# A change to a kernel

A Trainium2 kernel in raw Bass. Each change is traced through the code before it is run; then its result is given, and at the end why.

## The inputs

The reference program's inputs, by name, type and shape:

~~~text
x: float32 [8, 256, 256]
ctx_1024: float32 [8, 77, 256]
L0_attn_Wq: float32 [256, 16, 64]
L0_attn_Wkv_down: float32 [256, 64]
L0_attn_Wk_up: float32 [64, 16, 64]
L0_attn_Wv_up: float32 [64, 16, 64]
L0_attn_Wout: float32 [16, 64, 256]
L0_xattn_q_w: float32 [256, 256]
L0_xattn_q_b: float32 [256]
L0_xattn_kv_w: float32 [512, 256]
L0_xattn_kv_b: float32 [512]
L0_xattn_qn_w: float32 [16]
L0_xattn_qn_b: float32 [16]
L0_xattn_kn_w: float32 [16]
L0_xattn_kn_b: float32 [16]
L0_xattn_out_w: float32 [256, 256]
L0_xattn_out_b: float32 [256]
L0_ffn_gate_w: float32 [8, 256]
L0_ffn_w_gate: float32 [8, 1024, 256]
L0_ffn_w_up: float32 [8, 1024, 256]
L0_ffn_w_down: float32 [8, 256, 1024]
L1_attn_wq: float32 [256, 1024]
L1_attn_wk: float32 [256, 1024]
L1_attn_wv: float32 [256, 1024]
L1_attn_wo: float32 [1024, 256]
L1_attn_rel_emb: float32 [32, 16]
L1_xattn_Wq: float32 [256, 256]
L1_xattn_Wkv: float32 [512, 256]
L1_xattn_Wout: float32 [256, 256]
L1_xattn_bout: float32 [256]
L1_ffn_norm1_w: float32 [256]
L1_ffn_norm2_w: float32 [256]
L1_ffn_wq: float32 [256, 256]
L1_ffn_wk: float32 [256, 256]
L1_ffn_wv: float32 [256, 256]
L1_ffn_wo: float32 [256, 256]
L1_ffn_router_w: float32 [256, 8]
L1_ffn_sh_gate: float32 [256, 512]
L1_ffn_sh_up: float32 [256, 512]
L1_ffn_sh_down: float32 [512, 256]
L1_ffn_e_gate: float32 [8, 256, 512]
L1_ffn_e_up: float32 [8, 256, 512]
L1_ffn_e_down: float32 [8, 512, 256]
~~~

## The kernel

This version passes the check below. Parts that the changes do not touch are left out, as marked.

~~~python
from collections import namedtuple
from contextlib import ExitStack
from functools import partial
import concourse.bass as bass
from concourse import mybir
F32 = mybir.dt.float32
F32R = mybir.dt.float32r
BF16 = mybir.dt.bfloat16
I32 = mybir.dt.int32
U32 = mybir.dt.uint32
ALU = mybir.AluOpType
ACT = mybir.ActivationFunctionType
# ... lines 13 to 45 left out
        self.eng, self.sem, self.before, self.n = eng, sem, before, 0
# ... lines 47 to 81 left out
def context_stage(nc, name, kind, consts, x_in, x_out, w, gate_w=None, aff=None, follow=None):
# ... lines 83 to 88 left out
    NF = 2
# ... lines 90 to 95 left out
    with ExitStack() as ctx:
        def sb(n, shape, dt=F32):
            return ctx.enter_context(nc.sbuf_tensor(f"{name}_{n}", shape, dt))
# ... lines 99 to 101 left out
        xT = sb("xT", [P, 2, KD, S], F32R)
# ... lines 103 to 167 left out
        psS4 = ctx.enter_context(nc.psum_tensor(f"{name}_psS", [P, 4, 512], F32))
        psK = ctx.enter_context(nc.psum_tensor(f"{name}_psK", [P, 2, 512], F32))
        psO = ctx.enter_context(nc.psum_tensor(f"{name}_psO", [P, 512], F32))
        psF = ctx.enter_context(nc.psum_tensor(f"{name}_psF", [P, 512], F32))
        psS, psT, ring = psS4[:, 0:2, :], psS4[:, 2, :], (psS4[:, 3, :], psF[:])
# ... lines 173 to 179 left out
        item_taken = [sem(f"item_taken{n}") for n in range(NF)]
# ... lines 181 to 196 left out
        if rope:
            FRONT = [(("xT",), 0), (("q", 0), 0), (("q", 1), 0), (("cT", 0), 0), (("cT", 1), 0), (("cT", 2), 0), (("k",), 0),
                     (("xT",), 1), (("qT",), 0), (("kT",), 0), (("q", 0), 1), (("q", 1), 1), (("k",), 1)]
            FIRST = {(("kT",), 0): 0, (("q", 0), 1): 1}
        else:
            FRONT = [(("cT", 0), 0), (("cT", 1), 0), (("cT", 2), 0), (("xT",), 0), (("kT", 0, 0), 0), (("qT", 0), 0),
                     (("kT", 1, 0), 0), (("v", 0), 0), (("qT", 1), 0)]
            FIRST = {(("qT", 0), 0): 0, (("kT", 1, 0), 0): 1}
# ... lines 205 to 231 left out
        ORDER = list(FRONT)
# ... lines 233 to 252 left out
        def wait_taken(eng, what, b):
            eng.wait_ge(item_taken[NUMBER[what, b] % NF], TAKEN[what, b])
        def bank(what, b):
            return ring[NUMBER[what, b] % NF]
        def gone(what, b):
            return item_taken[NUMBER[what, b] % NF]
# ... lines 259 to 283 left out
        if follow:
            rest = follow(ctx, sem, {
                "psS": psS4, "psK": psK, "psO": psO, "psF": psF, "all_keys": all_keys, "all_values": all_values, "cT": cT, "raw": raw,
# ... lines 287 to 419 left out
        def _(pe):
# ... lines 421 to 524 left out
            def turn_top(n):
                pe.wait_ge(s_max[0], n + 1)
                pe.wait_ge(s_max[1], n + 1)
                for t in range(TT):
                    last = pe.transpose(psT[:, t * P:(t + 1) * P], top[:, n % 2, t, :], ident[:])
                last.then_inc(top_ready, 1)
            def turn_values(o):
                pe.wait_ge(o_copied, o + 1)
                for r in range(2):
                    for t in range(TT):
                        at = slice(r * S + t * P, r * S + (t + 1) * P)
                        last = pe.transpose(psO[:, at], oE[:, at], ident[:])
                last.then_inc(o_turned, 1)
            def turn_back(o):
                pe.wait_ge(o_norm, o + 1)
                for t in range(TT):
                    last = pe.transpose(psO[:, S + t * P:S + (t + 1) * P],
# ... lines 542 to 588 left out
            def values(n):
# ... lines 590 to 597 left out
                for j in range(4):
                    last = pe.matmul(psO[32 * j:32 * j + 32, par * S:(par + 1) * S],
# ... lines 600 to 602 left out
            for what, b in FRONT:
                item(what, b, 6 if rope and what == ("qT",) else 0)
                if (what, b) in FIRST:
                    if not rope and FIRST[what, b]:
                        pe.wait_ge(o_in, 32)
                        keep_busy(psT, 3)
                    scores(0, FIRST[what, b])
            keep_busy(psT, 3)
# ... lines 611 to 643 left out
        def _(act):
# ... lines 645 to 714 left out
            def exponential(n, half):
                act.wait_ge(k_ready, 2 * n + half + 1)
                if half == 0 and n >= 2:
                    act.wait_ge(v_done, n - 1)
                act.activation(pT[0:CTX, n % 2, 2 * half:2 * half + 2, :], psK[0:CTX, :, 0:S], ACT.Exp).then_inc(p_exp, 1)
            def copy_values(o):
# ... lines 721 to 723 left out
                act.activation(oE[:], psO[:], ACT.Copy).then_inc(o_copied, 1)
            def out_high(o):
# ... lines 726 to 728 left out
                act.activation(oT[:, 0, o % 2, :], psO[:, S:2 * S], ACT.Copy).then_inc(o_high, 1)
# ... lines 730 to 736 left out
            if rope:
                take(("xT",), 0)
                high_qk(0)
                for what, b in FRONT[1:6]:
# ... lines 741 to 744 left out
                for what, b in FRONT[6:]:
                    take(what, b)
                high_o()
            else:
                for j in range(3):
                    take(*FRONT[j])
                high_qk(1)
                take(*FRONT[3])
                high_qk(0)
                high_v()
                for what, b in FRONT[4:]:
# ... lines 756 to 758 left out
            for n in range(N):
                st = n % NST
                exponential(n, 0)
# ... lines 762 to 770 left out
                exponential(n, 1)
# ... lines 772 to 792 left out
        def _(dve):
# ... lines 794 to 881 left out
            def shift(n):
# ... lines 883 to 886 left out
                dve.scalar_tensor_tensor(out=shifted[:, n % 2, :], in0=qs[:, b % 2, st // 2, :],
                                         scalar=others[:, st % 2:st % 2 + 1], in1=psT[:, 0:S],
                                         op0=ALU.mult, op1=ALU.add).then_inc(q_shifted, 1)
            def out_norm(o):
# ... lines 891 to 893 left out
                turned = [psO[:, r * S:(r + 1) * S].rearrange("p (t j e) -> p (t j) e", t=TT, j=4) for r in range(2)]
# ... lines 895 to 901 left out
            def out_low(o):
                dve.wait_ge(o_high, o + 1)
                dve.tensor_tensor(oT[:, 1, o % 2, :], psO[:, S:2 * S], oT[:, 0, o % 2, :], ALU.subtract).then_inc(o_low, 1)
# ... lines 905 to 1062 left out
def self_programs(nc, name, consts, x_in, x_out, w, extra_out, ctx, sems, prev):
# ... lines 1064 to 1069 left out
    def sb(n, shape, dt=F32):
        return ctx.enter_context(nc.sbuf_tensor(f"{name}_{n}", shape, dt))
# ... lines 1072 to 1075 left out
    xT = sb("xT", [P, 2, KD, S], F32R)
# ... lines 1077 to 1106 left out
    psS, psK, psO, psF = prev["psS"], prev["psK"], prev["psO"], prev["psF"]
# ... lines 1108 to 1111 left out
    item_ready, item_high, item_taken, v_taken = sem("item_ready"), sem("item_high"), sem("item_taken"), sem("v_taken")
# ... lines 1113 to 1123 left out
    FRONT = (("xT",), ("qk", 0), ("qk", 1), ("v",))
    FRONT_HOMES = {("xT",): psS[:, 0, :], ("qk", 0): psS[:, 1, :], ("qk", 1): psS[:, 2, :], ("v",): psS[:, 0, :]}
    PLAN = {(0, 0): ("xT",), (0, 1): ("qk", 0), (1, 1): ("qk", 1), (2, 1): ("out",), (3, 1): ("v",)}
    def slot(n, half):
        b, st = divmod(n, NST)
        what = PLAN.get((st, half))
        at = b - 1 if what == ("out",) else b + 1
        return [(what, at)] if what and 0 <= at < B else []
    ORDER = [(f, 0) for f in FRONT]
# ... lines 1133 to 1140 left out
    def wait_taken(eng, what, b):
        if what[0] == "v":
            eng.wait_ge(v_taken, b + 1)
        else:
            eng.wait_ge(item_taken, TAKEN[what, b])
    def bank(what, b):
        return FRONT_HOMES.get(what, psF[:]) if b == 0 else psF[:]
# ... lines 1148 to 1243 left out
    def tensor_program(pe):
# ... lines 1245 to 1250 left out
        def item(what, b):
            at = NUMBER[what, b]
            if b == 0 and what in FRONT_HOMES:
# ... lines 1254 to 1290 left out
        def turn_values(o):
            pe.wait_ge(o_copied, o + 1)
            for r in range(2):
                for t in range(TT):
                    last = pe.transpose(psO[:, r * S + t * P:r * S + (t + 1) * P],
                                        oE[:, r * S + t * P:r * S + (t + 1) * P], ident[:])
            last.then_inc(o_turned, 1)
        def turn_back(o):
            pe.wait_ge(o_norm, o + 1)
            for t in range(TT):
                last = pe.transpose(psO[:, S + t * P:S + (t + 1) * P],
# ... lines 1302 to 1354 left out
        def values(n):
# ... lines 1356 to 1363 left out
            for kt in range(TT):
                for j in range(4):
                    h2 = 4 * (st // 2) + j
                    last = pe.matmul(psO[32 * j:32 * j + 32, par * S:(par + 1) * S],
# ... lines 1368 to 1409 left out
    def scalar_program(act):
# ... lines 1411 to 1434 left out
        def exponential(n, half):
            act.wait_ge(k_ready, 2 * n + half + 1)
            if half == 0 and n >= 2:
                act.wait_ge(v_done, n - 1)
            act.activation(pT[:, n % 2, 2 * half:2 * half + 2, :], psK[:], ACT.Exp).then_inc(p_exp, 1)
        def copy_values(o):
# ... lines 1441 to 1443 left out
            act.activation(oE, psO[:], ACT.Copy).then_inc(o_copied, 1)
        def out_high(o):
# ... lines 1446 to 1448 left out
            act.activation(oT[:, 0, o % 2, :], psO[:, S:2 * S], ACT.Copy).then_inc(o_high, 1)
# ... lines 1450 to 1477 left out
        for n in range(N):
            b, st = divmod(n, NST)
            exponential(n, 0)
# ... lines 1481 to 1490 left out
            exponential(n, 1)
# ... lines 1492 to 1498 left out
    def vector_program(dve):
# ... lines 1500 to 1514 left out
        def take(what, b):
            ps = bank(what, b)
            if what[0] == "xT":
                dve.wait_ge(item_high, HIGHS[what, b] + 1)
                dve.tensor_tensor(xT[:, 1, :, :].rearrange("p c s -> p (c s)"), ps,
                                  xT[:, 0, :, :].rearrange("p c s -> p (c s)"), ALU.subtract).then_inc(item_taken, 1)
            elif what[0] == "qk":
# ... lines 1522 to 1525 left out
                dve.tensor_tensor(qkl[:, o, :, :].rearrange("p z s -> p (z s)"), ps,
                                  qkh[:, b % 2, o, :, :].rearrange("p z s -> p (z s)"), ALU.subtract).then_inc(item_taken, 1)
            elif what[0] == "out":
# ... lines 1529 to 1531 left out
                dve.tensor_tensor(y[:].rearrange("p t d -> p (t d)"), ps,
                                  xb[:, b % RX, :, :].rearrange("p t d -> p (t d)"), ALU.add).then_inc(item_taken, 1)
# ... lines 1534 to 1550 left out
        def out_norm(o):
# ... lines 1552 to 1554 left out
            turned = [psO[:, r * S:(r + 1) * S].rearrange("p (t j e) -> p (t j) e", t=TT, j=4) for r in range(2)]
# ... lines 1556 to 1562 left out
        def out_low(o):
            dve.wait_ge(o_high, o + 1)
            dve.tensor_tensor(oT[:, 1, o % 2, :], psO[:, S:2 * S], oT[:, 0, o % 2, :], ALU.subtract).then_inc(o_low, 1)
# ... lines 1566 to 1618 left out
def wide_stage(nc, name, kind, consts, x_in, x_out, w, held=None):
    ident, ident_bf, mask_bf = consts[:3]
    latent = kind == "latent"
# ... lines 1622 to 1628 left out
    RX = 4
    RP = 3
    with ExitStack() as ctx:
        def sb(n, shape, dt=F32):
            return ctx.enter_context(nc.sbuf_tensor(f"{name}_{n}", shape, dt))
        if not latent:
            split_life, wqk, wv, wo, sums_in = held
            ctx.callback(split_life.close)
            x_in = sums_in.rearrange("(b t p) d -> b p t d", t=TT, p=P)
        sem = Semaphores(nc, name)
        ctx.callback(sem.close)
        xb = sb("xb", [P, RX, TT, D])
        xT = sb("xT", [P, 2, KD, S], F32R)
        probs = sb("probs", [P, RP, 2, PW])
        nmx = sb("nmx", [P, RP, 2, TT])
        sums = sb("sums", [P, RP, 2, TT])
        rinv = sb("rinv", [P, RP, 2, TT])
        pT = sb("pT", [P, 2, 2, PW])
        oT = sb("oT", [P, 2, NP, S], F32R)
        if latent:
            wo = sb("wo", [P, 2, NP, D], F32R)
        y = sb("y", [P, TT, D])
        xn = sb("xn", [P, TT, D])
        stats = sb("stats", [P, TT, 6])
        mv = sb("mv", [P, TT, 2])
        rstd = sb("rstd", [P, TT])
        minus_half = sb("minus_half", [P, TT])
        sbias = sb("sbias", [P, 2, 2, PW])
        if latent:
            later = sb("later", [P, 2 * P])
            raw_q = sb("raw_q", [P, KD, H * HD])
            raw_k = sb("raw_k", [64, H * HD])
            raw_v = sb("raw_v", [64, H * HD])
            raw_o = sb("raw_o", [P, NP, D])
            raw_d = sb("raw_d", [P, KD, 64])
            wqT = sb("wqT", [P, NP, D])
            bk = sb("bk", [P, NP, P])
            bv = sb("bv", [P, NP, P])
            wq = sb("wq", [P, 2, KD, NP, P], F32R)
            wd = sb("wd", [P, 2, KD, P], F32R)
            qT = sb("qT", [P, 2, NP, S])
            latT = sb("latT", [P, 2, S])
            lat = sb("lat", [P, 2, TT, 64])
        else:
            qk = sb("qk", [P, 2, NP, 2, S])
            wqkv = {"q": wqk[:, :, 0, :, :], "k": wqk[:, :, 1, :, :], "v": wv}
            in_stats = sb("in_stats", [P, TT, 6])
            in_mv = sb("in_mv", [P, TT, 2])
            in_rstd = sb("in_rstd", [P, TT])
            in_shift = sb("in_shift", [P, TT])
            vs = sb("vs", [P, 2, TT, H * HD])
            flip = sb("flip", [P, P])
            bias_up = sb("bias_up", [P, 4, 3 * P])
            bias = sb("bias", [P, H, 3 * P])
            homes = [ap.rearrange("p (h k) -> p h k", k=3 * P) for ap in
                     (vs[:, 0, :, :].rearrange("p t d -> p (t d)")[:, 0:15 * P], bias_up[:].rearrange("p h k -> p (h k)"),
                      vs[:, 1, :, :].rearrange("p t d -> p (t d)")[:, 0:15 * P],
                      pT[:].rearrange("p a b c -> p (a b c)")[:, 0:6 * P])]
            loads, upside_down = [], []
            for home in homes:
                loads.append((len(upside_down), home))
                upside_down += [home[:, n, :] for n in range(home.shape[1])]
            load_of = [max(n for n, (first, _) in enumerate(loads) if first <= h) for h in range(H)]
        psS = ctx.enter_context(nc.psum_tensor(f"{name}_psS", [P, 4, 512], F32))
        psT = ctx.enter_context(nc.psum_tensor(f"{name}_psT", [P, 2, 512], F32))
        psO = ctx.enter_context(nc.psum_tensor(f"{name}_psO", [P, 512], F32))
        psF = ctx.enter_context(nc.psum_tensor(f"{name}_psF", [P, 512], F32))
        q_in, k_in, v_in, d_in, o_in = (sem(k + "_in") for k in "qkvdo")
        x_in_sem = [sem(f"x_in{n}") for n in range(RX)]
        pre_ready, pre_taken, pre_zeroed, pre_high = sem("pre_ready"), sem("pre_taken"), sem("pre_zeroed"), sem("pre_high")
        w_ready = sem("w_ready")
        in_step, in_asked, in_rooted, in_shifted, x_normed = (sem("in_" + k) for k in ("step", "asked", "rooted", "shifted", "normed"))
        bias_in, bias_made = [sem(f"bias_in{n}") for n in range(4)], sem("bias_made")
        item_ready, item_high, item_taken = sem("item_ready"), sem("item_high"), sem("item_taken")
        s_ready, s_max, p_exp = sem("s_ready"), sem("s_max"), sem("p_exp")
        r_ready, p_norm = sem("r_ready"), sem("p_norm")
        t_ready, t_taken = sem("t_ready"), sem("t_taken")
        o_ready, o_high, o_taken = sem("o_ready"), sem("o_high"), sem("o_taken")
        ln_step, rs_asked, rs_done, halves = sem("ln_step"), sem("rs_asked"), sem("rs_done"), sem("halves")
        x_ready, x_stored = sem("x_ready"), sem("x_stored")
# ... lines 1709 to 1717 stand in the diff
            FRONT = (("xT",), ("qk", 0), ("qk", 1), ("qk", 2), ("v", 0, 0), ("v", 1, 0), ("v", 0, 1))
            PLAN = {(0, 1): ("v", 1, 1), (1, 1): ("out",), (4, 1): ("xT",), (5, 1): ("v", 0, 0), (6, 1): ("v", 1, 0),
                    (7, 1): ("v", 0, 1)}
            for p in range(NP):
                PLAN[p, 0] = ("qk", (p + 3) % NP)
        def batch_of(p, half, b):
# ... lines 1724 to 1729 stand in the diff
        ORDER = [(f, 0) for f in FRONT]
        SLOTS = {}
        for b in range(B):
            for (p, half), what in sorted(PLAN.items()):
                at = batch_of(p, half, b)
                if 0 <= at < B:
                    SLOTS[b, p, half] = len(ORDER)
                    ORDER.append((what, at))
# ... lines 1738 to 1746 stand in the diff
        def bank(what, b):
            return FRONT_HOMES.get(what, psF[:]) if b == 0 else psF[:]
        @block.sync
        def _(sp):
            def load_x(b):
                sp.dma_start(xb[:, b % RX, :, :], x_in[b, :, :, :]).then_inc(x_in_sem[b % RX], 16)
            if latent:
                sp.dma_start(raw_q[:], w["Wq"].rearrange("(c p) h k -> p c (h k)", p=P)).then_inc(q_in, 16)
                sp.dma_start(raw_k[:], w["Wk_up"].rearrange("c h k -> c (h k)")).then_inc(k_in, 16)
                sp.dma_start(raw_v[:], w["Wv_up"].rearrange("c h k -> c (h k)")).then_inc(v_in, 16)
                sp.dma_start(raw_d[:], w["Wkv_down"].rearrange("(c p) k -> p c k", p=P)).then_inc(d_in, 16)
                load_x(0)
                sp.dma_start(raw_o[:], w["Wout"].rearrange("h k o -> (h k) o").rearrange("(c p) o -> p c o", p=P))\
                    .then_inc(o_in, 16)
            else:
                load_x(0)
                load_x(1)
                for n, (first, home) in enumerate(loads):
                    sp.dma_start(home, bass.AP(tensor=w["diag"].tensor, offset=first * 512,
                                               ap=[[1, P], [512, home.shape[1]], [1, 3 * P]])).then_inc(bias_in[n], 16)
            for b in range(1 if latent else 2, RX - 1):
                load_x(b)
            for b in range(B):
                sp.wait_ge(x_ready, b + 1)
                if b + RX - 1 < B:
                    load_x(b + RX - 1)
                sp.dma_start(x_out[b, :, :, :], xn[:]).then_inc(x_stored, 16)
                sp.wait_ge(x_stored, 16 * (b + 1))
        @block.gpsimd
        def _(pool):
            pool.memset(minus_half[:], -0.5).then_inc(halves, 1)
            if latent:
                pool.memset(bk[:], 0.0).then_inc(pre_zeroed, 1)
                pool.memset(bv[:], 0.0).then_inc(pre_zeroed, 1)
                pool.memset(later[:], 0.0).then_inc(halves, 1)
                pool.wait_ge(halves, 2)
                pool.affine_select(out=later[:, P:2 * P], in_=later[:, P:2 * P], compare_op=ALU.is_ge, fill=MASKED,
                                   base=0, pattern=[[-1, P]], channel_multiplier=1).then_inc(halves, 1)
            else:
                pool.memset(flip[:], 0.0).then_inc(halves, 1)
                pool.wait_ge(halves, 2)
                pool.affine_select(out=flip[:], in_=flip[:], compare_op=ALU.not_equal, fill=1.0, base=1 - P,
                                   pattern=[[1, P]], channel_multiplier=1).then_inc(pre_zeroed, 1)
            pool.wait_ge(halves, 3 if latent else 2)
            def root_input(b):
                pool.wait_ge(in_asked, b + 1)
                pool.tensor_tensor(in_rstd[:], in_rstd[:], minus_half[:], ALU.pow).then_inc(in_rooted, 1)
            if not latent:
                root_input(0)
            def normalize(g):
                pool.wait_ge(r_ready, g + 1)
                r = g % RP
                if latent:
                    for t in range(TT):
                        v = probs[:, r, :, P * t:P * t + KEYS[t]]
                        last = pool.tensor_tensor(v, v, bcast(rinv[:, r, :, t], 2, KEYS[t]), ALU.mult)
                else:
                    v = probs[:, r, :, :].rearrange("p h (t k) -> p (h t) k", t=TT)
                    last = pool.tensor_tensor(v, v, bcast(rinv[:, r, :, :].rearrange("p h t -> p (h t)"), 2, S), ALU.mult)
                last.then_inc(p_norm, 1)
            def root(b):
                pool.wait_ge(rs_asked, b + 1)
                pool.tensor_tensor(rstd[:], rstd[:], minus_half[:], ALU.pow).then_inc(rs_done, 1)
            normalize(0)
            for g in range(G):
                if g + 1 < G:
                    normalize(g + 1)
                if g % NP == 3 and g >= NP:
                    root(g // NP - 1)
                if not latent and g % NP == 1 and g // NP + 1 < B:
                    root_input(g // NP + 1)
            root(B - 1)
        @block.tensor
        def _(pe):
            def terms(out, pairs, start=True, stop=True):
                n = 3 * len(pairs)
                for j, (l, r) in enumerate(pairs):
                    for k, (a, c) in enumerate(((0, 0), (0, 1), (1, 0))):
                        last = pe.matmul(out, l(a), r(c), start=(start and j + k == 0), stop=(stop and 3 * j + k == n - 1))
                return last
            def turn_bias(h):
                if h == 0:
                    pe.wait_ge(pre_zeroed, 1)
                pe.wait_ge(bias_in[load_of[h]], 16)
                if h >= 2:
                    pe.wait_ge(bias_made, h - 1)
# ... lines 1833 to 1841 stand in the diff
                elif n:
                    pe.wait_ge(item_taken, n)
                if what[0] == "xT":
                    if latent:
                        pe.wait_ge(x_in_sem[b % RX], 16 * (b // RX + 1))
                    else:
                        pe.wait_ge(x_normed, b + 1)
                    for c in range(KD):
                        for t in range(TT):
                            last = pe.transpose(ps[:, c * S + t * P:c * S + (t + 1) * P],
                                                xb[:, b % RX, t, c * P:(c + 1) * P], ident[:])
                elif what[0] == "latT":
                    pe.wait_ge(w_ready, 1)
                    last = terms(ps[:, 0:S], [(lambda a, c=c: wd[:, a, c, :], lambda a, c=c: xT[:, a, c, :])
                                               for c in range(KD)])
                elif what[0] == "lat":
                    for t in range(TT):
                        last = pe.transpose(ps[:, t * 64:(t + 1) * 64], latT[0:64, b % 2, t * P:(t + 1) * P],
                                            ident[:64, :64])
                elif what[0] == "q":
                    pe.wait_ge(w_ready, 5)
                    for j in range(2):
                        p = 2 * what[1] + j
                        last = terms(ps[:, j * S:(j + 1) * S],
                                     [(lambda a, c=c: wq[:, a, c, p, :], lambda a, c=c: xT[:, a, c, :])
                                      for c in range(KD)])
                elif what[0] == "qk":
                    for j, k in enumerate("qk"):
                        cols = slice(what[1] * P, (what[1] + 1) * P)
                        last = terms(ps[:, j * S:(j + 1) * S],
                                     [(lambda a, c=c: wqkv[k][:, a, c, cols], lambda a, c=c: xT[:, a, c, :])
                                      for c in range(KD)])
                elif what[0] == "v":
                    t, half = what[1:]
                    last = terms(ps, [(lambda a, c=c: xT[:, a, c, t * P:(t + 1) * P],
                                           lambda a, c=c: wqkv["v"][:, a, c, half * 512:half * 512 + 512])
                                          for c in range(KD)])
                else:
                    pe.wait_ge(o_taken, (b + 1) * NP)
                    if latent:
                        pe.wait_ge(w_ready, 9)
                    for t in range(TT):
                        last = terms(ps[:, t * D:(t + 1) * D], [(lambda a, p=p: oT[:, a, p, t * P:(t + 1) * P],
                                                                  lambda a, p=p: wo[:, a, p, :]) for p in range(NP)])
                last.then_inc(item_ready, 1)
            def scores(g):
                b, p = divmod(g, NP)
                slot = 2 * (g % 2)
                if g < 2 and latent:
                    pe.wait_ge(w_ready, 9)
                if latent:
                    pe.wait_ge(item_taken, max(taken(("q", p // 2), b), taken(("latT",), b)))
                else:
                    pe.wait_ge(item_taken, taken(("qk", p), b))
                if g >= 2:
                    pe.wait_ge(s_max, g - 1)
                for t in range(TT):
                    rows = slice(t * P, (t + 1) * P)
                    for j in range(2):
                        r = slice(64 * j, 64 * j + 64)
                        if latent:
                            last = pe.matmul(psS[:, slot + j, P * t:P * t + KEYS[t]], qT[r, b % 2, p, rows],
                                             latT[r, b % 2, 0:KEYS[t]], start=True, stop=True)
                        else:
                            last = pe.matmul(psS[:, slot + j, t * S:(t + 1) * S], qk[r, b % 2, p, 0, rows],
                                             qk[r, b % 2, p, 1, :], start=True, stop=True)
                last.then_inc(s_ready, 1)
            def turn(g):
                pe.wait_ge(p_norm, g + 1)
                if g:
                    pe.wait_ge(t_taken, g)
                for j in range(2):
                    for k in range(BLOCKS):
                        at = k if latent else 2 * (k % 2) + k // 2
                        for r in range(2):
                            q = slice(64 * r, 64 * r + 64)
                            n = (j * BLOCKS + k) * 64
                            last = pe.transpose(psT[:, r, n:n + 64], probs[q, g % RP, j, at * P:(at + 1) * P], ident[q, q])
                last.then_inc(t_ready, 1)
            def values(g):
# ... lines 1922 to 1925 left out
                pe.wait_ge(item_taken, taken(("lat",), b) if latent else
                           max(taken(("v", 0, p // 4), b), taken(("v", 1, p // 4), b)))
                for k in range(TT):
                    q0 = P * k if latent else 0
                    for j in range(2):
                        v = lat[:, b % 2, k, :] if latent else vs[:, b % 2, k, (2 * p + j) * HD:(2 * p + j + 1) * HD]
                        last = pe.matmul(psO[64 * j:64 * j + 64, q0:S], v, pT[:, g % 2, j, k * S:k * S + S - q0],
                                         start=(k == 0), stop=(k == TT - 1))
                last.then_inc(o_ready, 1)
            if latent:
# ... lines 1936 to 1943 left out
                for n, src in enumerate((raw_k, raw_v)):
                    pe.wait_ge((k_in, v_in)[n], 16)
                    for p in range(NP):
                        last = pe.transpose(psT[:, n, p * 64:(p + 1) * 64], src[:, p * P:(p + 1) * P], ident[:64, :64])
# ... lines 1948 to 1963 left out
            for what in FRONT[1:] if latent else FRONT:
# ... lines 1965 to 1968 left out
                if what in FIRST:
                    scores(FIRST[what])
# ... lines 1971 to 1976 left out
                turn(g)
                if (b, p, 1) in SLOTS:
                    item(*ORDER[SLOTS[b, p, 1]])
                if g:
                    values(g - 1)
            values(G - 1)
            item(("out",), B - 1)
        @block.scalar
        def _(act):
            def split(dst, src, scale=1.0):
                act.activation(dst, src, ACT.Copy, scale=scale).then_inc(pre_high, 1)
            def take(what, b):
                ps = bank(what, b)
                act.wait_ge(item_ready, taken(what, b))
                if what[0] == "xT":
                    act.activation(xT[:, 0, :, :].rearrange("p c s -> p (c s)"), ps, ACT.Copy).then_inc(item_high, 1)
                    return
                if what[0] == "latT":
                    ins = act.activation(latT[:, b % 2, :], ps[:, 0:S], ACT.Copy)
                elif what[0] == "lat":
                    ins = act.activation(lat[:, b % 2, :, :].rearrange("p t k -> p (t k)"), ps[:, 0:TT * 64], ACT.Copy)
                elif what[0] == "q":
                    ins = act.activation(qT[:, b % 2, 2 * what[1]:2 * what[1] + 2, :].rearrange("p a s -> p (a s)"),
                                         ps, ACT.Copy)
                elif what[0] == "qk":
                    ins = act.activation(qk[:, b % 2, what[1], :, :].rearrange("p a s -> p (a s)"), ps, ACT.Copy)
                else:
                    t, half = what[1:]
                    ins = act.activation(vs[:, b % 2, t, half * 512:half * 512 + 512], ps, ACT.Copy)
                ins.then_inc(item_taken, 1)
            def apply_input(b):
                act.wait_ge(in_shifted, b + 1)
                for t in range(TT):
                    ins = act.activation(xb[:, b % RX, t, :], xb[:, b % RX, t, :], ACT.Identity, bias=in_shift[:, t:t + 1],
                                         scale=in_rstd[:, t:t + 1])
                ins.then_inc(x_normed, 1)
            if latent:
                for quarter in range(4):
                    act.wait_ge(pre_ready, quarter + 1)
                    act.activation(wqT[:, 2 * quarter:2 * quarter + 2, :].rearrange("p a d -> p (a d)"),
                                   psS[:, quarter, :], ACT.Copy).then_inc(pre_taken, 1)
                act.wait_ge(pre_zeroed, 2)
                for n, (dst, scale) in enumerate(((bk, 0.125), (bv, 1.0))):
                    act.wait_ge(pre_ready, 5 + n)
                    for j in range(2):
                        r = slice(64 * j, 64 * j + 64)
                        act.activation(dst[r, :, r], psT[r, n, :].rearrange("p (a k) -> p a k", a=NP), ACT.Copy,
                                       scale=scale).then_inc(pre_taken, 1)
                take(("xT",), 0)
                act.wait_ge(d_in, 16)
                split(wd[:, 0, :, 0:64], raw_d[:])
                split(wd[:, 0, :, 64:P], raw_d[:])
                for quarter in range(4):
                    c, p0 = quarter // 2, 4 * (quarter % 2)
                    act.wait_ge(pre_ready, 7 + quarter)
                    split(wq[:, 0, c, p0:p0 + 4, :].rearrange("p a k -> p (a k)"), psS[:, quarter, :])
                for quarter in range(4):
                    act.wait_ge(pre_ready, 11 + quarter)
                    split(wo[:, 0, 2 * quarter:2 * quarter + 2, :].rearrange("p a d -> p (a d)"), psS[:, quarter, :])
            else:
                apply_input(0)
                take(("xT",), 0)
            def exponential(g):
                r = g % RP
                act.wait_ge(s_max, g + 1)
                if g >= RP:
                    act.wait_ge(t_ready, g - RP + 1)
                for j in range(2):
                    for t in range(TT):
                        at = slice(SEG[t], SEG[t] + KEYS[t])
                        ins = act.activation(probs[:, r, j, at], sbias[:, g % 2, j, at], ACT.Exp,
                                             bias=nmx[:, r, j, t:t + 1], scale=-1.0,
                                             accum_out=sums[:, r, j, t:t + 1])
                ins.then_inc(p_exp, 1)
            def take_out(g):
                act.wait_ge(o_ready, g + 1)
                if g % NP == 0 and g:
                    act.wait_ge(item_ready, taken(("out",), g // NP - 1))
                act.activation(oT[:, 0, g % NP, :], psO[:, 0:S], ACT.Copy).then_inc(o_high, 1)
            for n, what in enumerate(FRONT[1:]):
                take(what, 0)
                if n and FRONT[n] in FIRST:
                    exponential(FIRST[FRONT[n]])
            for g in range(G):
                b, p = divmod(g, NP)
                if g >= 2:
                    take_out(g - 2)
                for half in range(2):
                    if (b, p, half) in SLOTS:
                        what, at = ORDER[SLOTS[b, p, half]]
                        if what[0] != "out":
                            take(what, at)
                    if half == 0 and g + 2 < G:
                        exponential(g + 2)
                if not latent and p == 2 and b + 1 < B:
                    apply_input(b + 1)
            take_out(G - 2)
            take_out(G - 1)
        @block.vector
        def _(dve):
            def set_bias(heads):
                for h in heads:
                    dve.wait_ge(pre_ready, h + 1)
                    dve.tensor_copy(bias[:, h, :], psT[:, h % 2, 0:3 * P]).then_inc(bias_made, 1)
            def row_max(g):
                r, slot = g % RP, 2 * (g % 2)
                dve.wait_ge(s_ready, g + 1)
                if g >= 2:
                    dve.wait_ge(p_exp, g - 1)
                for j in range(2):
                    for t in range(TT):
                        a = (TT - 1 - t) * P
                        at = slice(SEG[t], SEG[t] + KEYS[t])
                        added = later[:, a:2 * P] if latent else bias[:, 2 * (g % NP) + j, a:a + S]
                        last = dve.tensor_tensor_reduce(
                            out=sbias[:, g % 2, j, at], in0=psS[:, slot + j, at], in1=added, scale=-1.0, scalar=LARGE,
                            op0=ALU.add, op1=ALU.min, accum_out=nmx[:, r, j, t:t + 1])
                last.then_inc(s_max, 1)
            def inverse(g):
                r = g % RP
                dve.wait_ge(p_exp, g + 1)
                dve.reciprocal(rinv[:, r, :, :].rearrange("p h t -> p (h t)"),
                               sums[:, r, :, :].rearrange("p h t -> p (h t)")).then_inc(r_ready, 1)
            def copy_turned(g):
                dve.wait_ge(t_ready, g + 1)
                if g >= 2:
                    dve.wait_ge(o_ready, g - 1)
                dve.tensor_copy(pT[:, g % 2, :, :].rearrange("p j (k r c) -> p r (j k) c", r=2, c=64),
                                psT[:, :, 0:PW].rearrange("p r (n c) -> p r n c", c=64)).then_inc(t_taken, 1)
            def out_low(g):
                dve.wait_ge(o_high, g + 1)
                dve.tensor_tensor(oT[:, 1, g % NP, :], psO[:, 0:S], oT[:, 0, g % NP, :], ALU.subtract).then_inc(o_taken, 1)
            def take(what, b):
                if what[0] == "xT":
                    dve.wait_ge(item_high, HIGHS[what, b] + 1)
                    dve.tensor_tensor(xT[:, 1, :, :].rearrange("p c s -> p (c s)"), psF[:],
                                      xT[:, 0, :, :].rearrange("p c s -> p (c s)"), ALU.subtract).then_inc(item_taken, 1)
                elif what[0] == "out":
                    dve.wait_ge(item_ready, taken(what, b))
                    dve.tensor_tensor(y[:].rearrange("p t d -> p (t d)"), psF[:],
                                      xb[:, b % RX, :, :].rearrange("p t d -> p (t d)"), ALU.add).then_inc(item_taken, 1)
            step = Chain(dve, ln_step, 0)
            if not latent:
                instep = Chain(dve, in_step, 0)
            def input_stats(b):
                dve.wait_ge(x_in_sem[b % RX], 16 * (b // RX + 1))
                for t in range(TT):
                    instep.done(dve.bn_stats(in_stats[:, t, :], xb[:, b % RX, t, :]))
                instep.wait()
                if b:
                    dve.wait_ge(x_normed, b)
                for t in range(TT):
                    instep.done(dve.bn_aggr(in_mv[:, t, :], in_stats[:, t, :]))
                instep.wait()
                dve.tensor_scalar(in_rstd[:], in_mv[:, :, 1], LN_EPS, None, ALU.add).then_inc(in_asked, 1)
            def input_shift(b):
                dve.wait_ge(in_rooted, b + 1)
                dve.scalar_tensor_tensor(out=in_shift[:], in0=in_mv[:, :, 0], scalar=-1.0, in1=in_rstd[:],
                                         op0=ALU.mult, op1=ALU.mult).then_inc(in_shifted, 1)
            def spread(b):
                dve.wait_ge(item_taken, taken(("out",), b))
                for t in range(TT):
                    step.done(dve.bn_stats(stats[:, t, :], y[:, t, :]))
                step.wait()
                for t in range(TT):
                    step.done(dve.bn_aggr(mv[:, t, :], stats[:, t, :]))
# ... lines 2143 to 2215 left out
def expert_choice_run(nc, consts, x_in, a, follow):
# ... lines 2217 to 2226 left out
    with ExitStack() as ctx:
        shelf = ctx.enter_context(nc.sbuf_tensor("shelf", [P, 2 * 2 * KD * I], F32))
        def sb(n, shape, dt=F32):
            return ctx.enter_context(nc.sbuf_tensor(f"ec_{n}", shape, dt))
# ... lines 2231 to 2522 left out
def moe_stage(nc, consts, x_in, base_in, x_out, a):
# ... lines 2524 to 2531 left out
    with ExitStack() as ctx:
        def sb(n, shape, dt=F32):
            return ctx.enter_context(nc.sbuf_tensor(f"moe_{n}", shape, dt))
# ... lines 2535 to 3101 left out
~~~

## The check

Each version is built for the chip and then run in the instruction-level simulator with its race detector on. The run must end, and the outputs must be finite and agree with the reference within bounds. A version can fail by a data race, a semaphore race, a deadlock, NaN or inf, wrong values, a read of memory that it has not written, or a refusal by the build. The simulator fills memory that was never written with NaN and refuses most reads of bytes that still belong to an earlier tile. The race detector takes semaphore waits and drains, with what follows from them, as order. Queue order serves between TensorE's matmuls and transposes, except in the row-tile case below; on another engine it does not order a compute instruction's write after an earlier compute instruction's read, whatever the distance. It also counts as data races, when nothing orders them, two engines on one PSUM bank and 32-partition quadrant, reads included; two matmuls from different row tiles of one tiling mode into one bank and quadrant; and two Pool instructions in which different Q7 cores both read or both write the same 16 partitions, the cores being counted from each operand's start partition. A wait on an engine's compute instruction covers its earlier compute instructions. Most reads of SBUF or PSUM bytes last written under another tensor's name are refused, padding included.

## Change 1, to the kernel above

~~~diff
--- before.py
+++ after.py
@@ -1709,9 +1709,9 @@
         block = ctx.enter_context(nc.Block())
         PLAN = {}
         if latent:
-            FRONT = (("xT",), ("latT",), ("q", 0), ("lat",), ("q", 1), ("q", 2), ("q", 3))
-            PLAN = {(0, 1): ("xT",), (1, 0): ("latT",), (1, 1): ("out",), (2, 0): ("lat",), (3, 0): ("q", 0),
-                    (4, 0): ("q", 1), (5, 0): ("q", 2), (6, 0): ("q", 3)}
+            FRONT = (("xT",), ("latT",), ("q", 0), ("lat",), ("q", 1))
+            PLAN = {(0, 0): ("q", 2), (1, 1): ("out",), (2, 0): ("q", 3), (3, 0): ("xT",), (4, 0): ("latT",),
+                    (5, 0): ("q", 0), (6, 0): ("lat",), (7, 0): ("q", 1)}
         else:
             TURNS = {("qk", 1): (0, 1, 2, 3), ("qk", 2): (4, 5), ("v", 0, 0): (6, 7, 8, 9), ("v", 1, 0): (10, 11, 12),
                      ("v", 0, 1): (13, 14, 15)}
@@ -1724,6 +1724,8 @@
             what = PLAN[p, half]
             if what[0] == "out":
                 return b - 1
+            if latent and what in (("q", 2), ("q", 3)):
+                return b
             if not latent and (half == 0 and p + 3 < NP or what == ("v", 1, 1)):
                 return b
             return b + 1
@@ -1738,9 +1740,8 @@
         ORDER.append((("out",), B - 1))
         NUMBER = {key: n for n, key in enumerate(ORDER)}
         HIGHS = {key: n for n, key in enumerate(k for k in ORDER if k[0][0] == "xT")}
-        FRONT_HOMES = {("q", 0): psT[:, 0, :], ("lat",): psO[:], ("q", 1): psT[:, 1, :], ("q", 3): psO[:]} if latent else \
+        FRONT_HOMES = {("q", 0): psT[:, 0, :], ("lat",): psO[:], ("q", 1): psT[:, 1, :]} if latent else \
             {what: psO[:] for n, what in enumerate(FRONT) if n and n % 2 == 0}
-        HELD = {("q", 2): ("latT",), ("q", 3): ("lat",)}
         FIRST = {("lat",): 0, ("q", 1): 1} if latent else {("qk", 1): 0, ("qk", 2): 1}
         def taken(what, b):
             return NUMBER[what, b] + 1
@@ -1833,9 +1834,7 @@
                 pe.matmul(psT[:, h % 2, 0:3 * P], flip[:], upside_down[h], start=True, stop=True).then_inc(pre_ready, 1)
             def item(what, b):
                 n, ps = NUMBER[what, b], bank(what, b)
-                if latent and b == 0 and what in HELD:
-                    pe.wait_ge(item_taken, taken(HELD[what], 0))
-                elif latent and b == 0 and what in FRONT_HOMES:
+                if latent and b == 0 and what in FRONT_HOMES:
                     pe.wait_ge(item_taken, taken(("latT",) if what == ("lat",) else ("xT",), 0))
                 elif not latent and 2 <= n < len(FRONT) and what[0] != "v":
                     pe.wait_ge(item_taken, n - 1)
~~~

### Trace

1. The hunks, in order.
 - Hunk 1: the latent `FRONT` shrinks from seven items to five, ending at `("q", 1)`. `PLAN` is rebuilt, with q2 at (0,0), out at (1,1), q3 at (2,0), xT at (3,0), latT at (4,0), q0 at (5,0), lat at (6,0) and q1 at (7,0).
 - Hunk 2: `batch_of` returns `b` for latent q2 and q3.
 - Hunk 3: `FRONT_HOMES` loses q3 (bank `psO`), and `HELD` goes. `FIRST` stays `{("lat",): 0, ("q", 1): 1}`.
 - Hunk 4: `item` loses its `HELD` branch, and with it the wait `item_taken >= taken(HELD[what], 0)` for q2 and q3 of batch 0.

2. Numbering by hand. `ORDER` is 0 xT, 1 latT, 2 q0, 3 lat, 4 q1. Batch 0's slots follow: 5 q2(0), 6 q3(0), 7 xT(1), 8 latT(1), 9 q0(1), 10 lat(1), 11 q1(1). Batch 1 gives 12 q2(1), 13 out(0), 14 q3(1), 15 xT(2). In the last batch only q2, out and q3 pass `0 <= at < B`, and the final out is appended. The numbers are consistent.

3. Does the removed wait leave `psF` unguarded? q2(0) is now n = 5 with no home, so it falls to `elif n: pe.wait_ge(item_taken, n)`, which is `item_taken >= 5`. Five items exist before it, so all are taken, including latT, the last user of `psF`. q3(0) waits for 6 in the same way. The new wait is stronger than the removed one, and the question closes there.

4. Are q and latT ready for the scores? The score loop lines 1971 to 1976 are left out. The ACT loop's `exponential(g + 2)` requires scores(g+2) to be issued around iteration g. Scores(4) needs q2(0), made at g=0. Scores(6) needs q3(0), made at g=2. Scores(8) needs q0(1) and latT(1), made at g=5 and g=4. Scores(10) needs q1(1), made at g=7. Each producer stands earlier, and `pe.wait_ge(item_taken, max(...))` names its number.

5. Is single-buffered `xT` overwritten too soon? q3(0), at g=2, is the last reader of batch 0. ACT's take of xT(1) waits `item_ready >= 8`, which PE raises after q3. The Trainium skill's TensorE page has matmuls complete in program order, so q3's reads are over. DVE's write of the low half waits on `item_high`. This closes.

6. Double-buffered tensors: q0(2) rewrites `qT[:, 0]` at g=13, when scores(0) to scores(3) are long finished (exponential has waited `s_max` past them). lat(2) at g=14 comes after `take_out(12)`, which waits `o_ready >= 13`, beyond values(7). Both are ordered by those waits.

7. Front banks: q0 and q1 sit in `psT`, which turn(0) overwrites. turn(0) waits `p_norm >= 1`, which follows exponential(0). Whether both takes precede that on ACT requires running ACT's front loop, next.

8. ACT's front loop is unchanged:
 `for n, what in enumerate(FRONT[1:]): take(what, 0); if n and FRONT[n] in FIRST: exponential(FIRST[FRONT[n]])`.
 By hand with the new `FRONT`:
 - n=0 takes latT, and the test fails on n.
 - n=1 takes q0; FRONT[1] is latT, not in `FIRST`.
 - n=2 takes lat; FRONT[2] is q0, not in `FIRST`.
 - n=3 takes q1; FRONT[3] is lat, so exponential(0) is issued.
 - The loop ends. `FRONT[1:]` has four entries, so n=4, where FRONT[4] is `("q", 1)`, never comes.
 Previously n=4 took q2 and issued exponential(1). Step 7's order holds, since q0 and q1 are both taken before exponential(0).

9. Is exponential(1) issued anywhere else on ACT? The main loop issues `exponential(g + 2)` from g=0, so it starts at 2. The whole printed ACT program continues from the front loop to `take_out(G - 1)` with no other call. Exponential(1) has vanished, although PE may still issue scores(1) through `if what in FIRST: scores(FIRST[what])`.

10. Consequences, by count. exponential(0) brings `p_exp` to 1, exponential(2) brings it to 2, and exponential(G-1) brings it to G-1. `inverse(1)` waits `p_exp >= 2`, intended for exponential(1), and is released by exponential(2). It then runs `dve.reciprocal(rinv[:, 1, ...], sums[:, 1, ...])`. `sums[:, 1]` is written only by exponential(g) with g % 3 == 1: the first was g=1, now missing, and the next is g=4. So the read meets bytes that this tensor has never had written. They hold NaN, or another stage's bytes if an earlier tensor lay there, which is a refused read. normalize(1) would likewise read `probs[:, 1]` unwritten.

11. Can exponential(2) actually be reached? It waits `s_max >= 3`. row_max(2) waits `s_ready >= 3` and `p_exp >= 1`. scores(2) waits for q1 (`item_taken >= 5`) and `s_max >= 1`. ACT's take of q2 waits `item_ready >= 6`, with PE's item waiting on 5 takes. Nothing there needs exponential(1). The DVE loop, lines 2143 to 2215, is left out: if inverse(1) is queued ahead of row_max(2), DVE stops on `p_exp >= 2` while ACT waits for `s_max >= 3`, a hang instead. With row_max(2) ahead, the unwritten read comes first.

12. Is there a race before that read? exponential(4), the next writer of `sums[:, 1]`, waits `t_ready >= 2`; turn(1) waits `p_norm >= 2`, normalize(1) waits `r_ready >= 2`, and that comes from inverse(1). The read and the later write are ordered. row_max(3) waits `p_exp >= 2` before rewriting `sbias[:, 1]`, and exponential(3) waits `s_max >= 4`. No race opens.

13. The end of the run: `inverse(G-1)` would wait `p_exp >= G`, while ACT supplies only G-1 increments. Should the run survive the read, this wait never ends.

14. One remaining place: xT moves from half 1 to half 0, and DVE must take it for `item_taken` to reach 8. The DVE loop is among the left-out lines, so this stays undecided, but it arises at g=3, after the fault of step 10.

15. Ranking. The lost exponential(1) is certain and leaves no passing schedule. The first event should be inverse(1) reading `sums[:, 1]` that no instruction of this tensor wrote. A deadlock would come first only if the hidden DVE order puts inverse(1) before row_max(2); otherwise it waits at the tail. Plain NaN is the weaker reading of the same event. The forecast is an unwritten read.

Verdict before the run: it reads memory that it has not written, or goes out of bounds (chance of passing: 2 in 100).

### Result

The version read memory that it had not written, or went out of bounds.

~~~text
RuntimeError: Attempt to read data for sbuf tensor L0a_sums (id: 14) accessed memory that's uninitialized
~~~

## Trying a fix

Steps 8 to 10 of the trace already found this fault. `L0a_sums` is the latent stage's `sums`; with exponential(1) lost, the likely refused read is slot 1 in `inverse(1)`. A repair must issue exponential(1) after the take of `("q", 1)`, the new last entry of `FRONT`, and before exponential(2).

~~~diff
--- before.py
+++ after.py
@@ -2057,4 +2057,6 @@
                 if n and FRONT[n] in FIRST:
                     exponential(FIRST[FRONT[n]])
+            if FRONT[-1] in FIRST:
+                exponential(FIRST[FRONT[-1]])
             for g in range(G):
                 b, p = divmod(g, NP)
~~~

ACT now issues exponential(0), exponential(1), then exponential(2), so `p_exp` again counts to G and `sums[:, 1]` is written before inverse(1). Its wait `s_max >= 2` needs scores(1), which PE issues right after q1 and before q2. The other kind ends `FRONT` with `("v", 0, 1)`, so it gains no call. The remaining risk is the left-out DVE loop: if it takes items of half 1 only, xT(1) at (3, 0) is never taken and the run stops there. Chance of passing: 62 in 100.

The patched version passed the check.

The run confirms the patch in the simulator; the patched version was not run on a chip. It cures the fault: `exponential(1)` is issued again, and `PLAN`, the shorter `FRONT` and the dropped `HELD` all stay. It gives up no part of the change. The forecast's risk rested on the left-out DVE loop, and the passing run rules out that stop at xT(1). The other kind's `FRONT` needs no mending, since its last item is not in `FIRST`.

## Why change 1 failed

The rule that decides the case comes from the check: most reads of memory that was never written are refused, as `inverse(1)`'s read of `sums[:, 1]` is here. The wait `p_exp >= 2` does not prevent this, because a wait for a count does not name the instruction that raised it. Before the change `("q", 2)` and `("q", 3)` followed `("q", 1)` in `FRONT`, so the test that looks one item back always reached it.

A chip would be harmed, by the code (not run): `inverse(1)` takes stale sums, `normalize(1)` multiplies unwritten `probs`, and `inverse(G-1)`, which `normalize(G-1)` needs, waits for ever.

The trace in hindsight. The forecast was right. Step 8 decided it: "n=4, where FRONT[4] is `("q", 1)`, never comes"; steps 9 and 10 carried it to `sums[:, 1]`. Step 11 left open whether the hidden DVE order would hang first; the message shows that an unwritten read was reached. Step 14 left DVE's take of xT undecided because its loop is not printed; the patched version, which keeps the new `PLAN`, closes that for the simulator. Step 13's endless tail wait was not reached in the failing run, and by its count it goes once `exponential(1)` is restored. The closings in steps 3 to 7 agree with the passing run; step 12 argues about the version without `exponential(1)`, whose run reported the unwritten read and no race.

To carry over. When a list that drives a lagging loop (handle item n, then act on the item before it) is shortened, run the last trip by hand and check that the new last item's deferred action is still issued before the main loop takes over.
